# A change to a kernel

A Trainium2 kernel in raw Bass. Each change is traced through the code before it is run; then its result is given, and at the end why.

## The inputs

From the reference program:

~~~python
kernel_name = 'mk_decoder_postln_d1_seqx_r4_25ef60'
~~~

The reference program's inputs, by name, type and shape:

~~~text
x: float32 [32, 256, 256]
ctx_1024: float32 [32, 256, 256]
L0_attn_W_in: float32 [1024, 256]
L0_attn_b_in: float32 [1024]
L0_attn_conv_w: float32 [512, 1, 3]
L0_attn_conv_b: float32 [512]
L0_attn_W_x: float32 [96, 512]
L0_attn_W_dt: float32 [512, 64]
L0_attn_b_dt: float32 [512]
L0_attn_A_log: float32 [512, 16]
L0_attn_W_out: float32 [256, 512]
L0_attn_b_out: float32 [256]
L0_xattn_w_q: float32 [256, 256]
L0_xattn_b_q: float32 [256]
L0_xattn_w_k: float32 [256, 256]
L0_xattn_b_k: float32 [256]
L0_xattn_w_v: float32 [256, 256]
L0_xattn_b_v: float32 [256]
L0_xattn_w_o: float32 [256, 256]
L0_xattn_b_o: float32 [256]
L0_ffn_w1: float32 [8, 256, 704]
L0_ffn_w3: float32 [8, 256, 704]
L0_ffn_w2: float32 [8, 704, 256]
~~~

## The kernel

This version passes the check below. Parts that the changes do not touch are left out, as marked.

~~~python
from contextlib import ExitStack
import numpy as np
import concourse.bass as bass
from concourse import mybir
F32 = mybir.dt.float32
F32R = mybir.dt.float32r
ALU = mybir.AluOpType
ACT = mybir.ActivationFunctionType
AX = mybir.AxisListType
P = 128
B, L, D = 32, 256, 256
DI, NS, RANK, TAPS = 512, 16, 64, 3
CH = 64
NCH = L // CH
ND = DI // P
KD = D // P
TT = L // P
H, DK = 16, 16
HG = 4
NG = H // HG
SK = 96
E, FF = 8, 704
FT = (FF + P - 1) // P
FL = FF - (FT - 1) * P
EC = L // E
ET = B * EC
EJ = ET // P
EPS = 1e-5
POOL_STATES = [n for n in range(NS) if n % 4 != 3]
DVE_STATES = [n for n in range(NS) if n not in POOL_STATES]
SLOTS = 16
O_IN = 3
O_CONV = 5
O_SILU = 8
O_XP = 9
O_DT = 10
O_SP = 12
O_LN = 14
O_W = 15
O_SCAN = 18
O_G = O_SCAN + NS + 3
O_OUT = O_G + 2
O_K = 44
O_N1 = 47
O_V = 44
O_X1T = 48
O_Q = 49
O_LD = 52
O_S = 54
O_MT = 59
O_E = 62
O_X1B = 74
O_ON = 70
O_ONT = 84
O_OF = 85
O_LN2 = 94
O_N2 = 95
STEPS_DEEP = O_N2 // SLOTS
UNROLL = 2
class Batch:
    def __init__(self, j, c):
        self.j, self.c, self.par = j, c, c % 2
    def value(self, per_batch, more):
        v = self.c * per_batch + more
        return v if self.j is None else self.j * (UNROLL * per_batch) + v
    def same_parity(self, per_batch):
        v = (self.c // 2 + 1) * per_batch
        return v if self.j is None else self.j * per_batch + v
    def ahead(self, n):
        return Batch(self.j, self.c + n) if self.j is not None else Batch(None, min(self.c + n, B - 1))
    def back(self, n):
        return Batch(self.j, self.c - n) if self.j is not None or self.c >= n else None
def wait(eng, sem, per_batch, batch, more):
    if batch is not None:
        eng.wait_ge(sem, batch.value(per_batch, more))
def wait_all(eng, counts_in, *waits):
    counts = []
    for i, (sem, per, b, more) in enumerate([w for w in waits if w[2] is not None]):
        count = b.value(per, more)
        if b.j is not None:
            eng.reg_mov(counts_in[i], count)
            count = eng.snap(counts_in[i])
        counts.append((sem, count))
    for sem, count in counts:
        eng.wait_ge(sem, count)
class Bank:
    def __init__(self):
        self.last = None
    def wait_read(self, eng, j):
        if self.last:
            sem, per_batch, v = self.last
            eng.wait_ge(sem, v if j is None else j * (UNROLL * per_batch) + v)
    def read_by(self, sem, per_batch, batch, more):
        self.last = (sem, per_batch, batch.c * per_batch + more)
    def leave_loop(self, iterations):
        sem, per_batch, v = self.last
        self.last = (sem, per_batch, v + UNROLL * per_batch * (iterations - 1))
def run_steps(eng, pieces, count, deep, shared=()):
    by_slot = [[(o // SLOTS, f) for o, f in pieces if o % SLOTS == s] for s in range(SLOTS)]
    def step(j, t):
        for slot in by_slot:
            for steps_back, piece in slot:
                c = t - steps_back
                if j is not None or 0 <= c < count:
                    piece(Batch(j, c))
    loop_from = deep + 2 + (count - deep) % UNROLL
    iterations = (count - loop_from) // UNROLL
    for t in range(loop_from):
        step(None, t)
    with eng.Fori(0, iterations) as j:
        for i in range(UNROLL):
            step(j, loop_from + i)
    for bank in shared:
        bank.leave_loop(iterations)
    for t in range(count, count + deep):
        step(None, t)
def number(eng, b):
    return b.value(1, 0) if b.j is None else eng.snap(b.value(1, 0))
def of_batch(eng, dram, b):
    return dram[bass.ds(number(eng, b), 1)].rearrange("a p k t -> (a p) k t")
def mixers(nc, io, x2_dram, q_dram, k_dram, m_dram):
    with ExitStack() as ctx:
        def sb(name, shape, dt=F32):
            return ctx.enter_context(nc.sbuf_tensor(name, shape, dt))
        def sem(name):
            return ctx.enter_context(nc.semaphore(name))
# ... lines 127 to 163 left out
        shift = sb("shift", [P, 2, TT])
        x1 = sb("x1", [P, 2, TT, D])
        x1b = sb("x1b", [P, TT, D])
        x1T = sb("x1T", [P, KD, L])
        ctxT = sb("ctxT", [P, KD, L])
        parts = sb("parts", [P, 2, KD, L], F32R)
        v = sb("v", [P, 2, TT, H, 2 * DK])
        q_st = sb("q_st", [SK, H, L], F32R)
        k_st = sb("k_st", [SK, H, L], F32R)
        mx = sb("mx", [P, H, TT])
        m_rows = sb("m_rows", [HG * TT, 2, 2, P], F32R)
        probs = sb("probs", [P, 2, TT, L])
        oT = sb("oT", [P, 2, L])
        rsum = sb("rsum", [P, TT, HG])
        on = sb("on", [P, TT, D])
        onT = x1T
        r2 = sb("r2", [P, TT, D])
        def bank(name, shape):
            return ctx.enter_context(nc.psum_tensor(name, shape, F32))
        y_ps = bank("y_ps", [P, ND, L])
        bc_ps = bank("bc_ps", [P, 2, L])
        a_ps = bank("a_ps", [P, 2, L])
        f_ps = bank("f_ps", [P, 2, L])
        s_ps = bank("s_ps", [P, TT, L])
        st_ps = bank("st_ps", [P, TT, L])
        pv_ps = bank("pv_ps", [P, L])
        s_const = sem("const_loaded")
        s_const_v = sem("const_set_dve")
# ... lines 192 to 213 left out
        s_lnA1 = sem("ln1_act")
        s_x1 = sem("x1_ready")
        s_x1T_mm, s_x1T = sem("x1T_transposed"), sem("x1T_ready")
        s_q_mm, s_q_hi, s_q_lo = sem("q_done"), sem("q_high"), sem("q_low")
        s_k_mm, s_k_hi, s_k_lo = sem("k_done"), sem("k_high"), sem("k_low")
        s_v_mm, s_v = sem("v_done"), sem("v_ready")
        s_q_dram, s_k_dram = sem("q_in_dram"), sem("k_in_dram")
        s_stack = [sem(f"stack_loaded_{gr}") for gr in range(NG)]
        s_s_mm, s_max = sem("scores_done"), sem("max_done")
        s_mT_mm, s_m_hi, s_m_lo = sem("max_transposed"), sem("max_high"), sem("max_low")
        s_m_dram, s_m_row = sem("max_in_dram"), sem("max_rows_loaded")
        s_st_mm, s_exp = sem("scoresT_done"), sem("probs_ready")
        s_pv, s_oT = sem("pv_done"), sem("oT_evacuated")
        s_on_mm, s_rsum, s_on = sem("heads_transposed"), sem("rsum_ready"), sem("heads_normalised")
        s_onT_mm, s_onT = sem("onT_transposed"), sem("onT_ready")
        s_of_mm = sem("attn_out_done")
        s_x1b = sem("x1_plus_bias")
# ... lines 231 to 235 left out
        NP_, NV_ = len(POOL_STATES), len(DVE_STATES)
# ... lines 237 to 241 left out
        N_CONST = len(consts) + 3 + 1
        STACK_DMAS = 9
        def state_done(eng, n, batch, sem_p, sem_v):
            if n in POOL_STATES:
                wait(eng, sem_p, NP_, batch, POOL_STATES.index(n) + 1)
            else:
                wait(eng, sem_v, NV_, batch, DVE_STATES.index(n) + 1)
        def over_channels(row):
            return row.unsqueeze(1).to_broadcast([P, ND, L])
        block = ctx.enter_context(nc.Block())
        @block.sync
        def _(sp):
            counts = [sp.alloc_register(f"count_{i}") for i in range(6)]
            for tile, name in consts:
                sp.dma_start(tile[:], io[name]).then_inc(s_const, 16)
# ... lines 257 to 260 left out
            def load_x(b):
                src = of_batch(sp, io["xT"], b)
                wait_all(sp, counts, (s_in_mm, 2 * ND, b.back(1), 2 * ND))
                sp.dma_start(xT[:], src).then_inc(s_xT, 16)
            def load_x_tok(b):
                src = of_batch(sp, io["x_tok"], b)
                wait_all(sp, counts, (s_r1, 1, b.back(1), 1))
                sp.dma_start(x_tok[:], src).then_inc(s_xtok, 16)
            def load_ctx(b):
                src = of_batch(sp, io["ctxT"], b)
                wait_all(sp, counts, (s_k_mm, KD, b.back(1), KD), (s_v_mm, TT, b.back(1), TT))
                sp.dma_start(ctxT[:], src).then_inc(s_ctxT, 16)
            def store_parts(dram, hi, lo, done):
                def piece(b):
                    wait_all(sp, counts, (hi, KD, b, KD), (lo, KD, b, KD),
                             *[(s, STACK_DMAS * 16, b.back(2), STACK_DMAS * 16) for s in s_stack])
                    dst = dram[b.par].rearrange("c (m p) t -> p c m t", p=P)
                    sp.dma_start(dst, parts[:].bitcast(F32)).then_inc(done, 16)
                return piece
            def load_stack(gr):
                def piece(b):
                    heads = slice(HG * gr, HG * gr + HG)
                    wait_all(sp, counts, (s_q_dram, 16, b, 16), (s_k_dram, 16, b, 16),
                             (s_st_mm, H, b.back(1), HG * gr + HG))
                    for row in range(4):
                        rows = slice(DK * row, DK * row + DK)
                        for stack, dram, part in ((q_st, q_dram, row // 2), (k_st, k_dram, row % 2)):
                            src = dram[b.par, part].rearrange("(h i) t -> i h t", i=DK)[:, heads, :]
                            sp.dma_start(stack[rows, heads, :].bitcast(F32), src).then_inc(s_stack[gr], 16)
                    sp.dma_start(q_st[4 * DK:4 * DK + 2, heads, :].bitcast(F32),
                                 k_st[4 * DK + 2:4 * DK + 4, heads, :].bitcast(F32)).then_inc(s_stack[gr], 16)
                return piece
            def max_rows(gr):
                def piece(b):
                    wait_all(sp, counts, (s_m_lo, NG, b, gr + 1), (s_m_row, NG * 16, b.back(1), 16 * gr + 16),
                             (s_s_mm, H, b, HG * gr + HG))
                    sp.dma_start(m_dram[gr].rearrange("c (r t) -> r c t", t=P),
                                 m_rows[:, gr % 2].bitcast(F32)).then_inc(s_m_dram, 16)
                    wait(sp, s_m_dram, NG * 16, b, 16 * gr + 16)
                    dst = q_st[4 * DK:4 * DK + 2, HG * gr:HG * gr + HG, :].rearrange("p h t -> p (h t)")
                    sp.dma_start(dst.bitcast(F32), m_dram[gr]).then_inc(s_m_row, 16)
                return piece
            def store_x2(b):
                rows = x2_dram.rearrange("(a e n r) d -> n e r a d", a=TT, e=P // EC, r=EC)
                rows = rows[bass.ds(number(sp, b), 1)].rearrange("n e r a d -> (n e) r a d")
                wait_all(sp, counts, (s_x2, TT, b, TT))
                for q in range(P // EC):
                    sp.dma_start(rows[q], r2[EC * q:EC * (q + 1)]).then_inc(s_x2_st, 16)
            run_steps(sp, [
                (0, load_x),
                (34, load_x_tok),
                (38, load_ctx),
                (O_K + 2, store_parts(k_dram, s_k_hi, s_k_lo, s_k_dram)),
                (O_Q + 2, store_parts(q_dram, s_q_hi, s_q_lo, s_q_dram)),
                *[(O_LD + HG * gr, load_stack(gr)) for gr in range(NG)],
                *[(O_MT + HG * gr, max_rows(gr)) for gr in range(NG)],
                (O_N2, store_x2),
            ], B, STEPS_DEEP)
            sp.wait_ge(s_x2_st, 16 * B * (P // EC))
            sp.wait_ge(s_q_dram, 16 * B)
            sp.wait_ge(s_k_dram, 16 * B)
            sp.wait_ge(s_m_dram, 16 * B * NG)
        @block.gpsimd
        def _(pool):
            pool.wait_ge(s_const, 16 * N_CONST)
            def dBu_piece(n):
                def piece(b):
                    wait(pool, s_spv, 4, b, 4)
                    wait(pool, s_bc_sb, NS, b, n + 1)
                    if n >= 4:
                        wait(pool, s_scan, NS, b, n - 3)
                    else:
                        wait(pool, s_scan, NS, b.back(1), NS + n - 3)
                    pool.tensor_tensor(dBu[:, n % 4], w[:, b.par], over_channels(bc_sb[:, n % 4, 0, :]),
                                       ALU.mult).then_inc(s_dBu_p, 1)
                return piece
            def hC_piece(n):
                def piece(b):
                    wait(pool, s_scan, NS, b, n + 1)
                    pool.tensor_tensor(h[:, n % 4], h[:, n % 4], over_channels(bc_sb[:, n % 4, 1, :]),
                                       ALU.mult).then_inc(s_hC_p, 1)
                return piece
            def x_bias(b):
                wait(pool, s_xtok, 16, b, 16)
                pool.tensor_tensor(x_tok[:], x_tok[:], b_out[:].unsqueeze(1).to_broadcast([P, TT, D]),
                                   ALU.add).then_inc(s_xb, 1)
            def x1_bias(b):
                wait(pool, s_x1, TT, b, TT)
                wait(pool, s_r2, 1, b.back(1), 1)
                pool.tensor_tensor(x1b[:], x1[:, b.par], b_o[:].unsqueeze(1).to_broadcast([P, TT, D]),
                                   ALU.add).then_inc(s_x1b, 1)
            run_steps(pool, [
                *[(O_SCAN + n + 1, hC_piece(n)) for n in POOL_STATES],
                *[(O_SCAN + n - 2, dBu_piece(n)) for n in POOL_STATES],
                (36, x_bias),
                (O_X1B, x1_bias),
            ], B, STEPS_DEEP)
        @block.scalar
        def _(act):
            act.wait_ge(s_const, 16 * N_CONST)
            nc.scalar.activation(a_neg[:], a_neg[:], ACT.Exp).then_inc(s_const_a, 1)
            nc.scalar.activation(sel[:].rearrange("p a m -> p (a m)"), h[:].rearrange("p a d t -> p (a d t)"),
                                 ACT.Copy).then_inc(s_const_a, 1)
            act.wait_ge(s_const_v, 9)
            def in_evac(m):
                def piece(b):
                    wait(act, s_in_mm, 2 * ND, b, m // 2 * 2 + 2)
                    if m < ND:
                        wait(act, s_spv, 4, b.back(1), 3)
                        dst = xc[:, m, TAPS - 1:]
                    else:
                        wait(act, s_g, 1, b.back(2), 1)
                        dst = gate[:, b.par, m - ND]
                    nc.scalar.activation(dst, a_ps[:, m % 2, :], ACT.Identity,
                                         bias=b_in[:, m:m + 1]).then_inc(s_in_ev, 1)
                return piece
            def silu(b):
                wait(act, s_in_ev, 2 * ND, b, 2 * ND)
                nc.scalar.activation(gate[:, b.par], gate[:, b.par], ACT.Silu).then_inc(s_silu, 1)
                wait(act, s_conv, ND, b, ND)
                nc.scalar.activation(u[:], u[:], ACT.Silu).then_inc(s_silu, 1)
            def xp_evac(b):
                wait(act, s_xp_mm, 1, b, 1)
                wait(act, s_bcs, 2, b.back(1), 2)
                wait(act, s_dt_mm, ND, b.back(1), ND)
                nc.scalar.activation(xp[:], a_ps[0:RANK + 2 * NS, 0, :], ACT.Copy).then_inc(s_xp, 1)
            def z_evac(d):
                def piece(b):
                    wait(act, s_dt_mm, ND, b, d // 2 * 2 + 2)
                    wait(act, s_spv, 4, b.back(1), 2)
                    nc.scalar.activation(z[:, d], a_ps[:, d % 2, :], ACT.Identity,
                                         bias=b_dt[:, d:d + 1]).then_inc(s_z, 1)
                return piece
# ... lines 394 to 402 left out
            def softplus_ln(b):
                wait(act, s_spv, 4, b, 1)
                wait(act, s_sp, 4, b, 3)
                nc.scalar.activation(e1[:], e1[:], ACT.Ln).then_inc(s_sp, 1)
            def norm_ln(i, s_steps, s_act, s_x):
                def piece(b):
                    wait(act, s_steps, 5, b, 5)
                    wait(act, s_x, TT, b.back(1), TT)
                    nc.scalar.activation(rstd[:, i], ln_tmp[:, i, 4], ACT.Ln, bias=eps[:, 0:1],
                                         scale=1.0 / D).then_inc(s_act, 1)
                return piece
            def norm_exp(i, s_act):
                def piece(b):
                    wait(act, s_act, 2, b, 1)
                    nc.scalar.activation(rstd[:, i], rstd[:, i], ACT.Exp, scale=-0.5).then_inc(s_act, 1)
                return piece
            def decay(n):
                def piece(b):
                    wait(act, s_spv, 4, b, 3)
                    if n >= 2:
                        wait(act, s_scan, NS, b, n - 1)
                    else:
                        wait(act, s_scan, NS, b.back(1), NS + n - 1)
                    for d in range(ND):
                        last = nc.scalar.activation(
                            dA[:, n % 2, d, :, 1:],
                            delta[:, b.par, d].rearrange("p (c t) -> p c t", t=CH)[:, :, 1:],
                            ACT.Exp, scale=a_neg[:, d, n:n + 1])
                    last.then_inc(s_dA, 1)
                return piece
            def bc_evac(n):
                def piece(b):
                    wait(act, s_bc_mm, NS, b, n + 1)
                    state_done(act, (n - 4) % NS, b if n >= 4 else b.back(1), s_hC_p, s_hC_v)
                    nc.scalar.activation(bc_sb[:, n % 4], bc_ps[:], ACT.Copy).then_inc(s_bc_sb, 1)
                return piece
            def x1T_evac(b):
                wait(act, s_x1T_mm, 1, b, 1)
                wait(act, s_of_mm, TT, b.back(3), TT)
                nc.scalar.activation(x1T[:], f_ps[:], ACT.Copy).then_inc(s_x1T, 1)
            def high(bias, s_mm, s_hi, s_dram, steps_back):
                def piece_for(m):
                    def piece(b):
                        wait(act, s_mm, KD, b, KD)
                        wait(act, s_dram, 16, b.back(steps_back), 16)
                        nc.scalar.activation(parts[:, 0, m], a_ps[:, m, :], ACT.Identity,
                                             bias=bias[:, m:m + 1]).then_inc(s_hi, 1)
                    return piece
                return piece_for
            k_high = high(b_k, s_k_mm, s_k_hi, s_q_dram, 1)
            q_high = high(b_q, s_q_mm, s_q_hi, s_k_dram, 0)
            def softmax_exp(hd):
                def piece(b):
                    wait(act, s_st_mm, H, b, hd + 1)
                    if hd >= 2:
                        wait(act, s_pv, H, b, hd - 1)
                    else:
                        wait(act, s_pv, H, b.back(1), H + hd - 1)
                    nc.scalar.activation(probs[:, hd % 2], st_ps[:], ACT.Exp,
                                         scale=float(DK) ** -0.5).then_inc(s_exp, 1)
                return piece
            def oT_evac(gr):
                def piece(b):
                    wait(act, s_pv, H, b, HG * gr + HG)
                    wait(act, s_on_mm, NG, b if gr >= 2 else b.back(1), gr - 1 if gr >= 2 else NG + gr - 1)
                    nc.scalar.activation(oT[:, gr % 2], pv_ps[:], ACT.Copy).then_inc(s_oT, 1)
                return piece
            def onT_evac(b):
                wait(act, s_onT_mm, 1, b, 1)
                wait(act, s_q_mm, KD, b.ahead(2), KD)
                nc.scalar.activation(onT[:], f_ps[:], ACT.Copy).then_inc(s_onT, 1)
            run_steps(act, [
                *[(O_K + 1, k_high(m)) for m in range(KD)],
                *[(O_Q + 1, q_high(m)) for m in range(KD)],
                *[(O_SCAN + n - 2, bc_evac(n)) for n in range(NS)],
                *[(O_E + HG * gr + HG + 1, oT_evac(gr)) for gr in range(NG)],
                *[(O_E + hd, softmax_exp(hd)) for hd in range(H)],
                *[(O_SCAN + n - 1, decay(n)) for n in range(NS)],
                *[(O_IN + m // 2, in_evac(m)) for m in range(2 * ND)],
                (O_SILU, silu),
                (O_XP, xp_evac),
                *[(O_DT + d // 2, z_evac(d)) for d in range(ND)],
                (O_SP, softplus_exp),
                (O_LN, softplus_ln),
                (O_LN + 32, norm_ln(0, s_ln1, s_lnA1, s_x1)),
                (O_LN2, norm_ln(1, s_ln2, s_lnA2, s_x2)),
                (O_LN + 32, norm_exp(0, s_lnA1)),
                (O_LN2, norm_exp(1, s_lnA2)),
                (O_X1T, x1T_evac),
                (O_ONT, onT_evac),
            ], B, STEPS_DEEP)
        @block.vector
        def _(dve):
            nc.vector.memset(one[:], 1.0).then_inc(s_const_v, 1)
            nc.vector.memset(eps[:], EPS).then_inc(s_const_v, 1)
            nc.vector.memset(xc[:, :, 0:TAPS - 1], 0.0).then_inc(s_const_v, 1)
            nc.vector.memset(dA[:], 0.0).then_inc(s_const_v, 1)
            nc.vector.memset(bcs[:].bitcast(F32), 0.0).then_inc(s_const_v, 1)
            nc.vector.memset(v[:], 1.0).then_inc(s_const_v, 1)
            nc.vector.memset(k_st[4 * DK:SK].bitcast(F32), 0.0).then_inc(s_const_v, 1)
            nc.vector.memset(q_st[4 * DK:SK].bitcast(F32), 0.0).then_inc(s_const_v, 1)
            dve.wait_ge(s_const_a, 1)
            nc.vector.tensor_scalar(a_neg[:], a_neg[:], -1.0, None, ALU.mult).then_inc(s_const_v, 1)
            dve.wait_ge(s_const_v, 7)
            nc.vector.memset(k_st[4 * DK:4 * DK + 2].bitcast(F32), 1.0).then_inc(s_const_v, 1)
            dve.wait_ge(s_const_a, 2)
            dve.wait_ge(s_const, 16 * N_CONST)
            def conv(d):
                def piece(b):
                    wait(dve, s_in_ev, 2 * ND, b, d + 1)
                    wait(dve, s_spv, 4, b.back(1), 4)
                    wait(dve, s_xp_mm, 1, b.back(1), 1)
                    nc.vector.tensor_scalar(u[:, d], xc[:, d, 0:L], conv_w[:, d, 0:1], conv_b[:, d:d + 1],
                                            ALU.mult, ALU.add).then_inc(s_conv1, 1)
                    wait(dve, s_conv1, 2 * ND, b, 2 * d + 1)
                    nc.vector.scalar_tensor_tensor(out=u[:, d], in0=xc[:, d, 1:L + 1], scalar=conv_w[:, d, 1:2],
                                                   in1=u[:, d], op0=ALU.mult, op1=ALU.add).then_inc(s_conv1, 1)
                    wait(dve, s_conv1, 2 * ND, b, 2 * d + 2)
                    nc.vector.scalar_tensor_tensor(out=u[:, d], in0=xc[:, d, 2:L + 2], scalar=conv_w[:, d, 2:3],
                                                   in1=u[:, d], op0=ALU.mult, op1=ALU.add).then_inc(s_conv, 1)
                return piece
            def bc_split(b):
                wait(dve, s_xp, 1, b, 1)
                wait(dve, s_bc_mm, NS, b.back(2), NS)
                bc = xp[RANK:RANK + 2 * NS]
                nc.vector.tensor_copy(bcs[0:2 * NS, b.par], bc).then_inc(s_bcs, 1)
                wait(dve, s_bcs, 2, b, 1)
                nc.vector.tensor_tensor(bcs[2 * NS:4 * NS, b.par], bc, bcs[0:2 * NS, b.par].bitcast(F32),
                                        ALU.subtract).then_inc(s_bcs, 1)
            def softplus_rounding(b):
                wait(dve, s_sp, 4, b, 3)
                nc.vector.scalar_tensor_tensor(out=e, in0=e1[:], scalar=-1.0, in1=e,
                                               op0=ALU.add, op1=ALU.subtract).then_inc(s_spv, 1)
                wait(dve, s_spv, 4, b, 1)
                nc.vector.scalar_tensor_tensor(out=e, in0=z[:], scalar=0.0, in1=e,
                                               op0=ALU.max, op1=ALU.subtract).then_inc(s_spv, 1)
            def softplus_sum(b):
                wait(dve, s_sp, 4, b, 4)
                wait(dve, s_spv, 4, b, 2)
                wait(dve, s_dA, NS, b.back(2), NS)
                nc.vector.tensor_tensor(delta[:, b.par], e, e1[:], ALU.add).then_inc(s_spv, 1)
                wait(dve, s_spv, 4, b, 3)
                wait(dve, s_silu, 2, b, 2)
                nc.vector.tensor_tensor(w[:, b.par], delta[:, b.par], u[:], ALU.mult).then_inc(s_spv, 1)
            def dBu_piece(n):
                def piece(b):
                    wait(dve, s_bc_sb, NS, b, n + 1)
                    wait(dve, s_spv, 4, b, 4)
                    nc.vector.tensor_tensor(dBu[:, n % 4], w[:, b.par], over_channels(bc_sb[:, n % 4, 0, :]),
                                            ALU.mult).then_inc(s_dBu_v, 1)
                return piece
            def scan(n):
                def piece(b):
                    wait(dve, s_dA, NS, b, n + 1)
                    state_done(dve, n, b, s_dBu_p, s_dBu_v)
                    if n >= 4:
                        wait(dve, s_sum, NS, b, n - 3)
                    else:
                        wait(dve, s_sum, NS, b.back(1), NS + n - 3)
                    nc.vector.tensor_tensor_scan(
                        h[:, n % 4].rearrange("p d t -> p (d t)"),
                        dA[:, n % 2].rearrange("p d c t -> p (d c t)"),
                        dBu[:, n % 4].rearrange("p d t -> p (d t)"), 0.0, ALU.mult, ALU.add).then_inc(s_scan, 1)
                return piece
            def hC_piece(n):
                def piece(b):
                    wait(dve, s_scan, NS, b, n + 1)
                    nc.vector.tensor_tensor(h[:, n % 4], h[:, n % 4], over_channels(bc_sb[:, n % 4, 1, :]),
                                            ALU.mult).then_inc(s_hC_v, 1)
                return piece
            def gating(b):
                wait(dve, s_sum, NS, b, NS)
                wait(dve, s_silu, 2, b, 1)
                wait(dve, s_spv, 4, b.ahead(1), 3)
                nc.vector.tensor_tensor(g[:], y_ps[:], gate[:, b.par], ALU.mult).then_inc(s_g, 1)
            def residual(i, r, s_mm, s_add, src_ps, add, s_r, s_st, s_free, free_per):
                def piece(b):
                    wait(dve, s_mm, TT, b, TT)
                    wait(dve, s_add, 1, b, 1)
                    wait(dve, s_free, free_per, b.back(1), free_per)
                    nc.vector.tensor_tensor(r[:], src_ps[:], add[:], ALU.add).then_inc(s_r, 1)
                    wait(dve, s_r, 1, b, 1)
                    for tt in range(TT):
                        nc.vector.bn_stats(st[:, i, tt], r[:, tt]).then_inc(s_st, 1)
                return piece
            def moments(i, s_st, s_steps, s_act):
                def piece(b):
                    wait(dve, s_st, TT, b, TT)
                    wait(dve, s_act, 2, b.back(1), 2)
                    t = ln_tmp[:, i]
                    nc.vector.tensor_tensor(t[:, 0], st[:, i, :, 1], st[:, i, :, 4], ALU.subtract).then_inc(s_steps, 1)
                    nc.vector.tensor_tensor(t[:, 1], st[:, i, :, 2], st[:, i, :, 5], ALU.add).then_inc(s_steps, 1)
                    nc.vector.tensor_tensor(t[:, 2], st[:, i, :, 1], st[:, i, :, 4], ALU.add).then_inc(s_steps, 1)
                    wait(dve, s_steps, 5, b, 1)
                    nc.vector.scalar_tensor_tensor(out=t[:, 3], in0=t[:, 0], scalar=float(D) / 4, in1=t[:, 0],
                                                   op0=ALU.mult, op1=ALU.mult).then_inc(s_steps, 1)
                    wait(dve, s_steps, 5, b, 4)
                    nc.vector.tensor_tensor(t[:, 4], t[:, 1], t[:, 3], ALU.add).then_inc(s_steps, 1)
                return piece
            def normalise(i, r, dst, s_act, s_steps, s_shift, s_x, s_free, free_per, free_back):
                def piece(b):
                    wait(dve, s_act, 2, b, 2)
                    wait(dve, s_steps, 5, b, 5)
                    nc.vector.scalar_tensor_tensor(out=shift[:, i], in0=ln_tmp[:, i, 2], scalar=-0.5,
                                                   in1=rstd[:, i], op0=ALU.mult, op1=ALU.mult).then_inc(s_shift, 1)
                    wait(dve, s_shift, 1, b, 1)
                    if s_free is not None:
                        wait(dve, s_free, free_per, b.back(free_back), free_per)
                    for tt in range(TT):
                        nc.vector.tensor_scalar(dst(b)[:, tt], r[:, tt], rstd[:, i, tt:tt + 1],
                                                shift[:, i, tt:tt + 1], ALU.mult, ALU.add).then_inc(s_x, 1)
                return piece
            def low(bias, s_hi, s_lo):
                def piece_for(m):
                    def piece(b):
                        wait(dve, s_hi, KD, b, KD)
                        nc.vector.scalar_tensor_tensor(out=parts[:, 1, m], in0=a_ps[:, m, :],
                                                       scalar=bias[:, m:m + 1], in1=parts[:, 0, m].bitcast(F32),
                                                       op0=ALU.add, op1=ALU.subtract).then_inc(s_lo, 1)
                    return piece
                return piece_for
            k_low, q_low = low(b_k, s_k_hi, s_k_lo), low(b_q, s_q_hi, s_q_lo)
            def v_evac(b):
                wait(dve, s_v_mm, TT, b, TT)
                wait(dve, s_pv, H, b.back(2), H)
                nc.vector.tensor_tensor(v[:, b.par, :, :, 0:DK],
                                        f_ps[:].rearrange("p a (h i) -> p a h i", i=DK),
                                        b_v[:].rearrange("p (h i) -> p h i", i=DK).unsqueeze(1)
                                        .to_broadcast([P, TT, H, DK]), ALU.add).then_inc(s_v, 1)
            def row_max(hd):
                def piece(b):
                    wait(dve, s_s_mm, H, b, hd + 1)
                    wait(dve, s_mT_mm, NG, b.back(1), hd // HG + 1)
                    nc.vector.tensor_reduce(mx[:, hd], s_ps[:], AX.X, ALU.max).then_inc(s_max, 1)
                return piece
            def max_parts(gr):
                def piece(b):
                    wait(dve, s_mT_mm, NG, b, gr + 1)
                    if gr >= 2:
                        wait(dve, s_m_dram, NG * 16, b, 16 * (gr - 1))
                    else:
                        wait(dve, s_m_dram, NG * 16, b.back(1), 16 * (NG + gr - 1))
                    src = s_ps[0:HG * TT, 0, 0:P]
                    nc.vector.tensor_scalar(m_rows[:, gr % 2, 0], src, -1.0, None, ALU.mult).then_inc(s_m_hi, 1)
                    wait(dve, s_m_hi, NG, b, gr + 1)
                    nc.vector.scalar_tensor_tensor(out=m_rows[:, gr % 2, 1], in0=src, scalar=-1.0,
                                                   in1=m_rows[:, gr % 2, 0].bitcast(F32), op0=ALU.mult,
                                                   op1=ALU.subtract).then_inc(s_m_lo, 1)
                return piece
            def head_norm(gr):
                def piece(b):
                    wait(dve, s_on_mm, NG, b, gr + 1)
                    src = f_ps[:, 0, :].rearrange("p (a h i) -> p a h i", a=TT, h=HG)
                    if gr:
                        wait(dve, s_on, NG, b, gr)
                    else:
                        wait(dve, s_on, NG, b.back(1), NG)
                    nc.vector.reciprocal(rsum[:], src[:, :, :, DK]).then_inc(s_rsum, 1)
                    wait(dve, s_rsum, NG, b, gr + 1)
                    wait(dve, s_onT_mm, 1, b.back(1), 1)
                    dst = on[:, :, HG * DK * gr:HG * DK * (gr + 1)].rearrange("p a (h i) -> p a h i", i=DK)
                    nc.vector.tensor_tensor(dst, src[:, :, :, 0:DK],
                                            rsum[:].unsqueeze(3).to_broadcast([P, TT, HG, DK]),
                                            ALU.mult).then_inc(s_on, 1)
                return piece
            run_steps(dve, [
# ... lines 669 to 672 left out
                *[(O_SCAN + n - 1, dBu_piece(n)) for n in DVE_STATES],
                *[(O_MT + HG * gr, max_parts(gr)) for gr in range(NG)],
                *[(O_CONV + d // 2, conv(d)) for d in range(ND)],
                (O_XP + 1, bc_split),
                (O_SP + 1, softplus_rounding),
                (O_W, softplus_sum),
                (O_OUT + 1, residual(0, r1, s_out_mm, s_xb, a_ps, x_tok, s_r1, s_st1, s_x1, TT)),
                (O_OUT + 2, moments(0, s_st1, s_ln1, s_lnA1)),
                (O_N1, normalise(0, r1, lambda b: x1[:, b.par], s_lnA1, s_ln1, s_shift1, s_x1, s_x1b, 1, 2)),
                *[(O_K + 1, k_low(m)) for m in range(KD)],
                *[(O_Q + 1, q_low(m)) for m in range(KD)],
                (O_V + 1, v_evac),
                *[(O_ON + HG * gr + 1, head_norm(gr)) for gr in range(NG)],
                (O_OF + 1, residual(1, r2, s_of_mm, s_x1b, f_ps, x1b, s_r2, s_st2, s_x2_st, 16 * P // EC)),
                (O_OF + 2, moments(1, s_st2, s_ln2, s_lnA2)),
                (O_N2, normalise(1, r2, lambda b: r2[:], s_lnA2, s_ln2, s_shift2, s_x2, None, 0, 0)),
            ], B, STEPS_DEEP)
        @block.tensor
        def _(pe):
            pe.wait_ge(s_const, 16 * N_CONST)
            pe.wait_ge(s_const_a, 2)
            pe.wait_ge(s_const_v, 10)
            bank_a, bank_f, bank_s = Bank(), Bank(), Bank()
            def mm(out, lhsT, rhs, first, last):
                return nc.tensor.matmul(out, lhsT, rhs, start=first, stop=last)
            def in_proj(m):
                def piece(b):
                    wait(pe, s_xT, 16, b, 16)
                    if m % 2 == 0:
                        bank_a.wait_read(pe, b.j)
                    for k in range(KD):
                        i = mm(a_ps[:, m % 2, :], w_in[:, k, m * P:(m + 1) * P], xT[:, k], k == 0, k == KD - 1)
                    i.then_inc(s_in_mm, 1)
                    bank_a.read_by(s_in_ev, 2 * ND, b, m + 1)
                return piece
            def x_proj(b):
                wait(pe, s_silu, 2, b, 2)
                bank_a.wait_read(pe, b.j)
                for k in range(ND):
                    i = mm(a_ps[0:RANK + 2 * NS, 0, :], w_x[:, k], u[:, k], k == 0, k == ND - 1)
                i.then_inc(s_xp_mm, 1)
                bank_a.read_by(s_xp, 1, b, 1)
            def dt_proj(d):
                def piece(b):
                    wait(pe, s_xp, 1, b, 1)
                    if d % 2 == 0:
                        bank_a.wait_read(pe, b.j)
                    mm(a_ps[:, d % 2, :], w_dt[:, d * P:(d + 1) * P], xp[:], True, True).then_inc(s_dt_mm, 1)
                    bank_a.read_by(s_z, ND, b, d + 1)
                return piece
            def broadcast(n):
                def piece(b):
                    wait(pe, s_bcs, 2, b, 2)
                    wait(pe, s_bc_sb, NS, b if n else b.back(1), n or NS)
                    mm(bc_ps[:, 0, :], sel[:, n], bcs[:, b.par], True, True)
                    mm(bc_ps[:, 1, :], sel[:, NS + n], bcs[:, b.par], True, True).then_inc(s_bc_mm, 1)
                return piece
            def state_sum(n):
                def piece(b):
                    state_done(pe, n, b, s_hC_p, s_hC_v)
                    if n == 0:
                        wait(pe, s_g, 1, b.back(1), 1)
                    for c in range(2):
                        i = mm(y_ps[:, 2 * c:2 * c + 2].rearrange("p d t -> p (d t)"), ident[:],
                               h[:, n % 4, 2 * c:2 * c + 2].rearrange("p d t -> p (d t)"), n == 0, n == NS - 1)
                    i.then_inc(s_sum, 1)
                return piece
            def out_proj(tt):
                def piece(b):
                    wait(pe, s_g, 1, b, 1)
                    if tt == 0:
                        bank_a.wait_read(pe, b.j)
                    for k in range(ND):
                        i = mm(a_ps[:, tt, :], g[:, k, tt * P:(tt + 1) * P], w_out[:, k], k == 0, k == ND - 1)
                    i.then_inc(s_out_mm, 1)
                    bank_a.read_by(s_r1, 1, b, 1)
                return piece
            def k_proj(m):
                def piece(b):
                    wait(pe, s_ctxT, 16, b, 16)
                    if m == 0:
                        bank_a.wait_read(pe, b.j)
                    for k in range(KD):
                        i = mm(a_ps[:, m, :], w_k[:, k, m * P:(m + 1) * P], ctxT[:, k], k == 0, k == KD - 1)
                    i.then_inc(s_k_mm, 1)
                    bank_a.read_by(s_k_lo, KD, b, m + 1)
                return piece
            def v_proj(tt):
                def piece(b):
                    wait(pe, s_ctxT, 16, b, 16)
                    if tt == 0:
                        bank_f.wait_read(pe, b.j)
                    for k in range(KD):
                        i = mm(f_ps[:, tt, :], ctxT[:, k, tt * P:(tt + 1) * P], w_v[:, k], k == 0, k == KD - 1)
                    i.then_inc(s_v_mm, 1)
                    bank_f.read_by(s_v, 1, b, 1)
                return piece
            def transpose(src, s_src, per, s_mm, s_read):
                def piece(b):
                    wait(pe, s_src, per, b, per)
                    bank_f.wait_read(pe, b.j)
                    for k in range(KD):
                        for tt in range(TT):
                            i = nc.tensor.transpose(f_ps[:, k, tt * P:(tt + 1) * P],
                                                    src(b)[:, tt, k * P:(k + 1) * P], ident[:])
                    i.then_inc(s_mm, 1)
                    bank_f.read_by(s_read, 1, b, 1)
                return piece
            def q_proj(m):
                def piece(b):
                    wait(pe, s_x1T, 1, b, 1)
                    if m == 0:
                        bank_a.wait_read(pe, b.j)
                    for k in range(KD):
                        i = mm(a_ps[:, m, :], w_q[:, k, m * P:(m + 1) * P], x1T[:, k], k == 0, k == KD - 1)
                    i.then_inc(s_q_mm, 1)
                    bank_a.read_by(s_q_lo, KD, b, m + 1)
                return piece
            def scores(hd):
                def piece(b):
                    wait(pe, s_stack[hd // HG], STACK_DMAS * 16, b, STACK_DMAS * 16)
                    bank_s.wait_read(pe, b.j)
                    for tt in range(TT):
                        i = mm(s_ps[:, tt], q_st[:, hd, tt * P:(tt + 1) * P], k_st[:, hd], True, True)
                    i.then_inc(s_s_mm, 1)
                    bank_s.read_by(s_max, H, b, hd + 1)
                return piece
            def max_transpose(gr):
                def piece(b):
                    wait(pe, s_max, H, b, HG * gr + HG)
                    bank_s.wait_read(pe, b.j)
                    nc.tensor.transpose(s_ps[0:HG * TT, 0, 0:P],
                                        mx[:, HG * gr:HG * gr + HG].rearrange("p h a -> p (h a)"),
                                        ident[:]).then_inc(s_mT_mm, 1)
                    bank_s.read_by(s_m_lo, NG, b, gr + 1)
                return piece
            def scores_T(hd):
                def piece(b):
                    wait(pe, s_m_row, NG * 16, b, 16 * (hd // HG) + 16)
                    wait(pe, s_exp, H, b if hd else b.back(1), hd or H)
                    for kt in range(TT):
                        i = mm(st_ps[:, kt], k_st[:, hd, kt * P:(kt + 1) * P], q_st[:, hd], True, True)
                    i.then_inc(s_st_mm, 1)
                return piece
            def pv(hd):
                def piece(b):
                    wait(pe, s_exp, H, b, hd + 1)
                    wait(pe, s_v, 1, b, 1)
                    if hd % HG == 0:
                        gr = hd // HG
                        wait(pe, s_oT, NG, b if gr else b.back(1), gr or NG)
                    j = hd % HG
                    for kt in range(TT):
                        i = mm(pv_ps[2 * DK * j:2 * DK * (j + 1)], v[:, b.par, kt, hd], probs[:, hd % 2, kt],
                               kt == 0, kt == TT - 1)
                    i.then_inc(s_pv, 1)
                return piece
            def head_transpose(gr):
                def piece(b):
                    wait(pe, s_oT, NG, b, gr + 1)
                    bank_f.wait_read(pe, b.j)
                    for tt in range(TT):
                        i = nc.tensor.transpose(f_ps[:, 0, tt * P:(tt + 1) * P], oT[:, gr % 2, tt * P:(tt + 1) * P],
                                                ident[:])
                    i.then_inc(s_on_mm, 1)
                    bank_f.read_by(s_on, NG, b, gr + 1)
                return piece
            def attn_out(tt):
                def piece(b):
                    wait(pe, s_onT, 1, b, 1)
                    if tt == 0:
                        bank_f.wait_read(pe, b.j)
                    for k in range(KD):
                        i = mm(f_ps[:, tt, :], onT[:, k, tt * P:(tt + 1) * P], w_o[:, k], k == 0, k == KD - 1)
                    i.then_inc(s_of_mm, 1)
                    bank_f.read_by(s_r2, 1, b, 1)
                return piece
            run_steps(pe, [
                *[(O_SCAN + n - 2, broadcast(n)) for n in range(NS)],
                *[(O_E + hd, scores_T(hd)) for hd in range(H)],
                *[(O_E + hd + 1, pv(hd)) for hd in range(H)],
                *[(O_SCAN + n + 3, state_sum(n)) for n in range(1, NS)],
                *[(O_MT + HG * gr, max_transpose(gr)) for gr in range(NG)],
                *[(O_S + hd, scores(hd)) for hd in range(H)],
                *[(O_IN + m // 2, in_proj(m)) for m in range(2 * ND)],
                (O_XP, x_proj),
                *[(O_DT + d // 2, dt_proj(d)) for d in range(ND)],
                *[(O_OUT, out_proj(tt)) for tt in range(TT)],
                *[(O_K, k_proj(m)) for m in range(KD)],
                *[(O_V, v_proj(tt)) for tt in range(TT)],
                (O_X1T, transpose(lambda b: x1[:, b.par], s_x1, TT, s_x1T_mm, s_x1T)),
                *[(O_Q, q_proj(m)) for m in range(KD)],
                *[(O_ON + HG * gr, head_transpose(gr)) for gr in range(NG)],
                (O_ONT, transpose(lambda b: on[:], s_on, NG, s_onT_mm, s_onT)),
                *[(O_OF, attn_out(tt)) for tt in range(TT)],
                (O_SCAN + 3, state_sum(0)),
            ], B, STEPS_DEEP, (bank_a, bank_f, bank_s))
def experts(nc, io, x2_dram, out):
    with ExitStack() as ctx:
        def sb(name, shape, dt=F32):
            return ctx.enter_context(nc.sbuf_tensor(name, shape, dt))
        def sem(name):
            return ctx.enter_context(nc.semaphore(name))
        HALF = ET // 2
        ident = sb("ident_ffn", [P, P])
        eps = sb("eps_ffn", [P, 1])
        w1, w3 = sb("w1", [P, 2, KD, FF]), sb("w3", [P, 2, KD, FF])
        w2 = sb("w2", [P, 2, FT, D])
        x2 = sb("x2", [P, 2, EJ, D])
        x2T = sb("x2T", [P, KD, ET])
        hT = sb("hT", [P, FT, ET])
        silu = sb("silu", [P, 2, HALF])
        st = sb("st_ffn", [P, 2, EJ, 6])
        tmp = sb("ln_tmp_ffn", [P, 5, EJ])
        rstd, shift = sb("rstd_ffn", [P, EJ]), sb("shift_ffn", [P, EJ])
        def bank(name):
            return ctx.enter_context(nc.psum_tensor(name, [P, HALF], F32))
        t_ps, g_ps, u_ps, d_ps = ([bank(f"{n}{i}") for i in range(2)] for n in ("t_ps", "g_ps", "u_ps", "d_ps"))
        f_const, f_const_v = sem("ffn_const_loaded"), sem("ffn_const_set")
        f_x, f_w13, f_w2 = ([sem(f"{n}_loaded_{i}") for i in range(2)] for n in ("x2", "w13", "w2"))
        f_t_mm, f_t = sem("x2T_transposed"), sem("x2T_ready")
# ... lines 894 to 898 left out
        OUTS = P // EC
        block = ctx.enter_context(nc.Block())
        @block.sync
        def _(sp):
            counts = [sp.alloc_register(f"expert_count_{i}") for i in range(4)]
            sp.dma_start(ident[:], io["ident"]).then_inc(f_const, 16)
            sp.wait_ge(f_const_v, 3)
            def load(b):
                e_at = bass.ds(number(sp, b), 1)
                tokens = x2_dram.rearrange("(e j p) d -> e p j d", e=E, p=P)[e_at]
                wait_all(sp, counts, (f_out, 16 * OUTS, b.back(2), 16 * OUTS))
                sp.dma_start(x2[:, b.par], tokens.rearrange("a p j d -> (a p) j d")).then_inc(f_x[b.par], 16)
                wait_all(sp, counts, (f_d_mm, EJ, b.back(2), EJ))
                for tile, name in ((w1, "w1"), (w3, "w3")):
                    src = io[name].rearrange("e (k p) f -> e p k f", p=P)[e_at]
                    sp.dma_start(tile[:, b.par], src.rearrange("a p k f -> (a p) k f")).then_inc(f_w13[b.par], 16)
                full = (FT - 1) * P
                src = io["w2"][e_at, 0:full].rearrange("a (k p) d -> (a p) k d", p=P)
                sp.dma_start(w2[:, b.par, 0:FT - 1], src).then_inc(f_w2[b.par], 16)
                src = io["w2"][e_at, full:FF].rearrange("a p d -> (a p) d")
                sp.dma_start(w2[0:FL, b.par, FT - 1], src).then_inc(f_w2[b.par], 16)
            def store(b):
                rows = out.rearrange("(j q) (e r) d -> e q r j d", q=OUTS, r=EC)
                rows = rows[bass.ds(number(sp, b), 1)].rearrange("a q r j d -> (a q) r j d")
                wait_all(sp, counts, (f_n, EJ, b, EJ))
                for q in range(OUTS):
                    sp.dma_start(rows[q], x2[EC * q:EC * (q + 1), b.par]).then_inc(f_out, 16)
# ... lines 926 to 928 left out
        def _(act):
            act.wait_ge(f_const_v, 3)
            def xT_evac(b):
                wait(act, f_u_mm, 2 * FT, b.back(1), 2 * FT)
                for i in range(2 * KD):
                    wait(act, f_t_mm, 2 * KD, b, i + 1)
                    nc.scalar.activation(x2T[:, i // 2, HALF * (i % 2):HALF * (i % 2 + 1)], t_ps[i % 2][:],
                                         ACT.Copy).then_inc(f_t, 1)
            def gates(b):
                for i in range(2 * FT):
                    m = P if i // 2 < FT - 1 else FL
                    wait(act, f_g_mm, 2 * FT, b, i + 1)
                    if i >= 2:
                        wait(act, f_h, 2 * FT, b, i - 1)
                    else:
                        wait(act, f_h, 2 * FT, b.back(1), 2 * FT + i - 1)
                    nc.scalar.activation(silu[0:m, i % 2], g_ps[i % 2][0:m], ACT.Silu).then_inc(f_silu, 1)
            def norm(b):
                wait(act, f_ln, 5, b, 5)
                wait(act, f_n, EJ, b.back(1), EJ)
                nc.scalar.activation(rstd[:], tmp[:, 4], ACT.Ln, bias=eps[:, 0:1], scale=1.0 / D).then_inc(f_act, 1)
                wait(act, f_act, 2, b, 1)
                nc.scalar.activation(rstd[:], rstd[:], ACT.Exp, scale=-0.5).then_inc(f_act, 1)
# ... lines 952 to 974 left out
            def residuals(b):
                for t in range(EJ):
                    wait(dve, f_d_mm, EJ, b, t + 1)
                    nc.vector.tensor_tensor(x2[:, b.par, t], d_ps[t % 2][:, 0:D], x2[:, b.par, t],
                                            ALU.add).then_inc(f_r, 1)
                    wait(dve, f_r, EJ, b, t + 1)
                    nc.vector.bn_stats(st[:, b.par, t], x2[:, b.par, t]).then_inc(f_st, 1)
# ... lines 982 to 1038 left out
def decoder_layer(nc, io, out):
    x2_dram = nc.dram_tensor("x2_rows", (E * ET, D), F32, kind="Internal").ap()
    q_dram = nc.dram_tensor("q_parts_dram", (2, 2, D, L), F32, kind="Internal").ap()
    k_dram = nc.dram_tensor("k_parts_dram", (2, 2, D, L), F32, kind="Internal").ap()
    m_dram = nc.dram_tensor("max_rows_dram", (NG, 2, HG * L), F32, kind="Internal").ap()
    mixers(nc, io, x2_dram, q_dram, k_dram, m_dram)
    experts(nc, io, x2_dram, out)
def layouts(inputs):
    def columns(a, *shape):
        a = np.asarray(a)
        return a.reshape(-1, P, *a.shape[1:]).swapaxes(0, 1).reshape(P, -1, *shape)
    def tokens_last(a):
        return np.asarray(a).transpose(0, 2, 1).reshape(B, KD, P, L).transpose(0, 2, 1, 3)
# ... lines 1052 to 1074 left out
def kernel(**inputs):
# ... lines 1076 to 1079 left out
    io = {k.removeprefix("in_"): nc.dram_tensor(k, a.shape, mybir.dt.from_np(a.dtype), kind="ExternalInput").ap()
          for k, a in arrays.items()}
    out = nc.dram_tensor("out", (B, L, D), F32, kind="ExternalOutput").ap()
# ... lines 1083 to 1086 left out
~~~

## The check

Each version is built for the chip and then run in the instruction-level simulator with its race detector on. The run must end, and the outputs must be finite and agree with the reference within bounds. A version can fail by a data race, a semaphore race, a deadlock, NaN or inf, wrong values, a read of memory that it has not written, or a refusal by the build. The simulator fills memory that was never written with NaN and refuses most reads of bytes that still belong to an earlier tile.

## Change 1, to the kernel above

~~~diff
--- before.py
+++ after.py
@@ -48,8 +48,8 @@
 O_LD = 52
 O_S = 54
 O_MT = 59
-O_E = 62
-O_X1B = 74
+O_E = 63
+O_X1B = 77
 O_ON = 70
 O_ONT = 84
 O_OF = 85
@@ -290,16 +290,6 @@
                     sp.dma_start(q_st[4 * DK:4 * DK + 2, heads, :].bitcast(F32),
                                  k_st[4 * DK + 2:4 * DK + 4, heads, :].bitcast(F32)).then_inc(s_stack[gr], 16)
                 return piece
-            def max_rows(gr):
-                def piece(b):
-                    wait_all(sp, counts, (s_m_lo, NG, b, gr + 1), (s_m_row, NG * 16, b.back(1), 16 * gr + 16),
-                             (s_s_mm, H, b, HG * gr + HG))
-                    sp.dma_start(m_dram[gr].rearrange("c (r t) -> r c t", t=P),
-                                 m_rows[:, gr % 2].bitcast(F32)).then_inc(s_m_dram, 16)
-                    wait(sp, s_m_dram, NG * 16, b, 16 * gr + 16)
-                    dst = q_st[4 * DK:4 * DK + 2, HG * gr:HG * gr + HG, :].rearrange("p h t -> p (h t)")
-                    sp.dma_start(dst.bitcast(F32), m_dram[gr]).then_inc(s_m_row, 16)
-                return piece
             def store_x2(b):
                 rows = x2_dram.rearrange("(a e n r) d -> n e r a d", a=TT, e=P // EC, r=EC)
                 rows = rows[bass.ds(number(sp, b), 1)].rearrange("n e r a d -> (n e) r a d")
@@ -313,7 +303,6 @@
                 (O_K + 2, store_parts(k_dram, s_k_hi, s_k_lo, s_k_dram)),
                 (O_Q + 2, store_parts(q_dram, s_q_hi, s_q_lo, s_q_dram)),
                 *[(O_LD + HG * gr, load_stack(gr)) for gr in range(NG)],
-                *[(O_MT + HG * gr, max_rows(gr)) for gr in range(NG)],
                 (O_N2, store_x2),
             ], B, STEPS_DEEP)
             sp.wait_ge(s_x2_st, 16 * B * (P // EC))
@@ -471,7 +460,23 @@
                 wait(act, s_onT_mm, 1, b, 1)
                 wait(act, s_q_mm, KD, b.ahead(2), KD)
                 nc.scalar.activation(onT[:], f_ps[:], ACT.Copy).then_inc(s_onT, 1)
+            def max_store(gr):
+                def piece(b):
+                    wait(act, s_m_lo, NG, b, gr + 1)
+                    wait(act, s_m_row, NG * 16, b.back(1), 16 * gr + 16)
+                    act.dma_start(m_dram[gr].rearrange("c (r t) -> r c t", t=P),
+                                  m_rows[:, gr % 2].bitcast(F32)).then_inc(s_m_dram, 16)
+                return piece
+            def max_load(gr):
+                def piece(b):
+                    wait(act, s_m_dram, NG * 16, b, 16 * gr + 16)
+                    wait(act, s_s_mm, H, b, HG * gr + HG)
+                    dst = q_st[4 * DK:4 * DK + 2, HG * gr:HG * gr + HG, :].rearrange("p h t -> p (h t)")
+                    act.dma_start(dst.bitcast(F32), m_dram[gr]).then_inc(s_m_row, 16)
+                return piece
             run_steps(act, [
+                *[(O_MT + HG * gr + 1, max_store(gr)) for gr in range(NG)],
+                *[(O_MT + HG * gr + 2, max_load(gr)) for gr in range(NG)],
                 *[(O_K + 1, k_high(m)) for m in range(KD)],
                 *[(O_Q + 1, q_high(m)) for m in range(KD)],
                 *[(O_SCAN + n - 2, bc_evac(n)) for n in range(NS)],
~~~

### Trace

1. Hunks in order.
- Constants: `O_E` 62→63 moves `scores_T`, `pv`, `softmax_exp`, `oT_evac` one slot later. `O_X1B` 74→77 moves the Pool's `x1_bias` (x1b, x1, s_x1b).
- SP's `max_rows` definition is removed (m_dram, m_rows, q_st rows 64:66, s_m_dram, s_m_row).
- SP's step entries for `max_rows` are removed.
- ACT gains `max_store` (m_rows → m_dram, s_m_dram) and `max_load` (m_dram → q_st, s_m_row), at `O_MT + 4gr + 1` and `+ 2`.

2. Order on an engine. `run_steps` puts a piece with offset o in slot o % 16, o // 16 steps back, so batch c's piece sits at position 16c + o. Ties follow list order. `STEPS_DEEP` = 95 // 16 = 5, and `loop_from` = 5 + 2 + 27 % 2 = 8. Steps 0 to 7 are therefore static.

3. Removed waits. `max_rows` waited on s_m_lo, on the previous batch's s_m_row, on s_s_mm and on s_m_dram. `max_store` keeps the first two and `max_load` the last two. SP's final `s_m_dram` wait of 16·B·NG is still met by 4 stores per batch.

4. New ACT DMAs. Stores sit at 60, 64, 68, 72 and loads at 61, 65, 69, 73. Is each operand legal? Both ends are SBUF or DRAM, without cast or transpose, and ACT issues HWDGE DMAs. The load reads m_dram after s_m_dram reaches 16gr+16, the full count, as the Trainium skill's DMA page asks for a dependent DMA. m_rows is reused only after `wait(dve, s_m_dram, ...)` for the group two earlier. Closed.

5. Can two DMAs share a count in flight? For s_m_dram, load(gr) waits for store(gr) before store(gr+1) is issued on ACT. For s_m_row, load(gr+1) needs s_m_lo(gr+1), which needs `max_transpose(gr+1)` on PE at 63+4gr. `scores_T(4gr)` is now also at 63+4gr, a tie. PE's list names `scores_T` before `max_transpose`, and `scores_T(4gr)` waits for s_m_row ≥ 16gr+16. For the next batch, `scores_T(12)` at 75 ties with `max_transpose(0)` at 59+16 = 75, and the list order is the same. So load(gr) has landed before load(gr+1) is issued. Closed.

6. q_st rows 64:66: `max_load` waits for s_s_mm = 4gr+4, so the scores that need the zero rows are done. Those scores had waited for all nine `s_stack` DMAs, so the zero copy has landed. Closed.

7. `x1_bias` at 77 waits for s_x1 (position 47) and the previous batch's s_r2 (86−16 = 70). Its reader, `residual(1)`, is at 86. `normalise` at 47 waits for s_x1b two batches back, at 77−32 = 45. All of these positions are earlier than the waiter. Closed.

8. Attention chain after the shift. `scores_T(hd)` 63+hd, `softmax_exp(hd)` 63+hd, `pv(hd)` 64+hd, `oT_evac(gr)` 68+4gr, `head_transpose(gr)` 70+4gr. `oT_evac(gr)` needs pv(4gr+3) at 67+4gr. `pv(0)` at 64 needs the previous batch's `oT_evac(3)` at 80−16 = 64, which needs pv(15) at 79−16 = 63. ACT's `max_store(1)` comes first at 64, but it needs s_m_lo(1) from 63. Within one batch nothing closes a cycle here.

9. Waits across batches on the moved pieces: `v_evac` has `wait(dve, s_pv, H, b.back(2), H)`. It sits at `O_V + 1` = 45. The last pv two batches earlier sits at 63+15+1 = 79, minus 32 = 47. Before the change it was 46. The DVE thus waits for a PE piece at a later position. Does PE reach 47 without needing v_evac(b) itself?

10. PE from position 44 of batch b on, bank_f users only. `v_proj` at 44 (slot 12) does `bank_f.read_by(s_v, 1, b, 1)`. The other bank_f users are x1 transpose 48 (slot 0), head_transpose 70, 74, 78, 82 (slots 6, 10, 14, 2), on transpose 84 (slot 4) and attn_out 85 (slot 5). Slot 13 has none. The next user after `v_proj(b)` is therefore `head_transpose(2)` of batch b−2, at 78−32 = 46, slot 14. Its `bank_f.wait_read(pe, b.j)` waits for s_v of batch b.

11. Old order in slot 14: pv(15) had offset 62+16 = 78 and head_transpose(2) also 78. PE's list names `pv` before `head_transpose`, so pv(15) was issued first, s_pv was completed, v_evac ran, and head_transpose(2) went on. New order: pv(15) has offset 79, slot 15, after head_transpose(2) in slot 14.

12. Real numbers, step t = 4. In slot 12, v_proj(0) and v_proj(1) of batch 2 set `bank_f.last` = (s_v, 1, 3). In slot 13, DVE's `v_evac` for batch 2 waits for s_pv ≥ 0·16+16 = 16. On PE, pv(13) of batch 0 is in slot 13 and pv(14) in slot 14, which makes s_pv = 15. Then head_transpose(2) of batch 0 waits for s_oT ≥ 3, given by ACT at 76, and for s_v ≥ 3. s_v is 2 after batches 0 and 1, and only v_evac of batch 2 adds the third. pv(15) of batch 0 is in slot 15 of the same step, behind that wait.

13. Could another instruction break it? s_pv is incremented only by `pv`, on PE. s_v is incremented only by `v_evac`, on DVE. Both engines sit at a `wait_ge` in program order, and a later instruction cannot pass it. The cycle is: PE waits for s_v ≥ 3, DVE waits for s_pv ≥ 16, and pv(15) is queued behind PE's wait. It does not depend on DMA timing.

14. Remaining place: scores(8) at 62 (slot 14) also now precedes pv(15), and it waits for the reader of scores(7). The position of `row_max` is in the left-out lines 669 to 672, so nothing is claimed there. Step 12 does not need it. Earlier steps have no batch 2 in `v_evac` (t = 3 gives batch 1, whose `b.back(2)` is None), so the run gets as far as t = 4.

15. Ranking: the new DMAs on ACT are ordered by steps 3 to 6. Moving `O_E` by one while `O_ON` stays at 70 takes away the tie that let pv(15) go ahead of head_transpose(2). The result should be a certain mutual wait of PE and DVE in the prologue, on every schedule, with no race found that comes first. The forecast is a deadlock.

Verdict before the run: it deadlocks (chance of passing: 3 in 100).

### Result

The version deadlocked.

~~~text
DeadlockException: Deadlock detected!
simulate(): machine quiescent with 13 timeline(s) still parked — deadlock:
  Core 0: PE waits for DVE, DVE waits for PE.
  The program has branches, so an instruction said to be still to come may never run.
  Core 0: PE is stuck at I-9537 (Matmult, kernel.py:702): max_done (Sem152) is 23 and must be >= 24. DVE I-6089 (TensorReduce, kernel.py:641) would add 1, but comes 3 instructions after I-6084, where DVE is stuck; 136 more instructions would add to it.
  Core 0: DVE is stuck at I-6084 (TensorTensor, kernel.py:633): pv_done (Sem160) is 15 and must be >= 16. PE I-9554 (Matmult, kernel.py:702) would add 1, but comes 13 instructions after I-9537, where PE is stuck; 144 more instructions would add to it.
  Core 0: ACT is stuck at I-2879 (EventSemaphore, just before kernel.py:426): bc_broadcast (Sem118) is 63 and must be >= 64. PE I-9546 (Matmult, 
~~~

## Trying a fix

Steps 11 to 14 found it. DVE at kernel.py:633 is `v_evac` of batch 2, needing pv_done 16. PE at max_done 24 is batch 1's `scores(8)`, step 14's place, ahead of batch 0's `pv(15)`. The message is cut at ACT. Repair: `O_V` must follow the later pv.

~~~diff
--- before.py
+++ after.py
@@ -43,5 +43,5 @@
 O_K = 44
 O_N1 = 47
-O_V = 44
+O_V = 47
 O_X1T = 48
 O_Q = 49
~~~

`v_proj` enters PE slot 15 after `pv(15)`, and `v_evac` enters DVE slot 0. `v_proj` then waits for `head_norm(2)`, in DVE slot 15 before `v_evac`; the x1 transpose waits for `v_evac`, still ahead of `pv(0)` of that batch on DVE. `load_ctx` keeps its explicit `s_v_mm` wait. The new risk is the tie in slot 0, along with the left-out positions of `row_max` and `scan`, or a fault in the ACT DMAs that the deadlock hid. Chance of passing: 84 in 100.

The patched version passed the check.

The pass confirms that placing `v_evac` at 48, after `pv(15)` at 47, ends the mutual wait; the patched version was not run on a chip. It cures the fault and keeps all of change 1. It gives up slack: `v_proj` runs three slots later, nearer to the next batch's `load_ctx` at 54. The try cites "Steps 11 to 14", but steps 12 and 13 name s_v as PE's wait; PE stopped earlier, at `scores(8)`. The try also puts "`pv(0)` of that batch on DVE": `pv` runs on PE, at 64, and `v_evac` at 48 is the DVE piece it waits for. The DVE list entries for `row_max` and `scan` are left out, so for their order against the moved `v_evac` the passing run is the only evidence.

## Why change 1 failed

The rule comes from the code: each engine meets its `wait_ge` in issue order, so a piece that another engine waits for must not stand behind a wait whose release comes, directly or through further engines, only after that other engine's own wait.

In the passing kernel `pv(15)` shared slot 14 with `scores(8)` and was listed before it, so it was issued first. That list order protected `v_evac`, though its slot was earlier.

A chip would hang too, since the Trainium skill's page on hangs names unsatisfiable semaphore waits as a cause. That was not run.

The trace in hindsight. Steps 9 and 11 decided it: `v_evac` needs `pv(15)`, which falls after slot 14's waits once `O_E` is 63.

Step 13 is false where it says "PE waits for s_v ≥ 3". PE waits at `scores(8)` of batch 1, which PE's list places before `head_transpose`. Step 12's "Then head_transpose(2)" skips that piece.

Step 14 named `scores(8)` and left it open because the `row_max` entry is left out; the message settles it. The s_v cycle of step 12 follows from the code but lies behind the reported one and was not reached. The patched version removes it as well: `v_proj` at 47 now follows both `head_transpose(2)` and `pv(15)`.

To carry over. When a group of pieces moves by one slot in such a pipelined schedule, check each wait of another engine on the moved pieces, also across batches; here the one on the last piece decided. List in issue order every wait that now stands before that piece on its engine, across all shared banks, and look for the first one whose release comes only after the other engine's own wait.
